# A change to a kernel

A Trainium2 kernel in raw Bass. Each change is traced through the code before it is run; then its result is given, and at the end why.

## The inputs

From the reference program:

~~~python
kernel_name = 'mk_decoder_postln_d1_seqx_r4_be1f2b'
~~~

The reference program's inputs, by name, type and shape:

~~~text
x: float32 [16, 128, 256]
ctx_1024: float32 [16, 128, 256]
L0_attn_Wq: float32 [256, 256]
L0_attn_bq: float32 [256]
L0_attn_Wk: float32 [256, 256]
L0_attn_bk: float32 [256]
L0_attn_Wv: float32 [256, 256]
L0_attn_bv: float32 [256]
L0_attn_Wo: float32 [256, 256]
L0_attn_bo: float32 [256]
L0_attn_ln_g: float32 [256]
L0_attn_ln_b: float32 [256]
L0_xattn_Wq: float32 [256, 256]
L0_xattn_bq: float32 [256]
L0_xattn_Wk: float32 [256, 256]
L0_xattn_bk: float32 [256]
L0_xattn_Wv: float32 [256, 256]
L0_xattn_bv: float32 [256]
L0_xattn_Wo: float32 [256, 256]
L0_xattn_bo: float32 [256]
L0_ffn_wg1: float32 [256, 64]
L0_ffn_bg1: float32 [64]
L0_ffn_wg2: float32 [64, 8]
L0_ffn_w_in: float32 [8, 256, 512]
L0_ffn_w_out: float32 [8, 512, 256]
~~~

## The kernel

This version passes the check below. Parts that the changes do not touch are left out, as marked.

~~~python
from contextlib import ExitStack
import numpy as np
import concourse.bass as bass
from concourse import mybir
f32 = mybir.dt.float32
f16 = mybir.dt.float16
bf16 = mybir.dt.bfloat16
ACT = mybir.ActivationFunctionType
ALU = mybir.AluOpType
AX = mybir.AxisListType
NB, S, D = 16, 128, 256
NH, DH = 16, 16
NE, HID, G = 8, 512, 64
P = 128
KC = D // P
HC = HID // P
WSCALE = 256.0
PSCALE = 64.0
EPS = 1e-5
GT = 4
HALVES = 2
TW = HALVES * P
MAXT = (2 * NB * S + NE * (TW - 1)) // TW
TR = 4
MAXI = -(-MAXT // TR)
MAXC = MAXI * TR * HALVES
SPARE = TW
MAGIC = 1.5 * 2 ** 23
CQV, CK, CO, CQ2, CK2, CV2, CO2 = 0, 512, 768, 1024, 1280, 1536, 1792
NPW = 2048
RQV, RO, RV2, RO2, NROW = 0, 512, 768, 1024, 1280
VK, VK2, VQ2, VG, VB, NVEC = 0, 2, 4, 6, 8, 10
def decoder_layer(nc, x, ctx, wpack, rows, vecs, wg1, bg1, wg2, w_in, w_out, out):
    x2d = nc.dram_tensor("x2d", (NB * S + SPARE, D), f32).ap()
    tokens = nc.dram_tensor("tokens", (NB * S + SPARE, D), f32).ap()
    es = ExitStack()
    with es:
        def sb(name, shape, dt=f32):
            return es.enter_context(nc.sbuf_tensor(name, shape, dt))
        def pair(name, shape, dt=f32):
            return [sb(f"{name}{i}", shape, dt) for i in range(2)]
        def sem(name):
            return es.enter_context(nc.semaphore(name))
# ... lines 44 to 48 left out
        neghalf = sb("neghalf", [P, NB])
# ... lines 50 to 57 left out
        X = pair("X", [P, D])
        C = pair("C", [P, D])
        XTh = pair("XTh", [P, KC, P], f16)
        XTl = pair("XTl", [P, KC, P], f16)
        QV = pair("QV", [P, 2 * D])
        qmax = pair("qmax", [P, NH])
        QS = pair("QS", [P, D])
        QE = pair("QE", [P, D])
        kmax = pair("kmax", [P, KC])
        knb = pair("knb", [P, KC])
        KE = pair("KE", [P, KC, P])
        ksum = pair("ksum", [P, KC])
        krec = pair("krec", [P, KC])
        QKT = pair("QKT", [P, 2 * KC, P])
        ST = pair("ST", [P, KC, P + 8])
        qrec = pair("qrec", [P, NH])
        ON = pair("ON", [P, D])
        OL = pair("OL", [P, D])
        OTh = pair("OTh", [P, KC, P], f16)
        OTl = pair("OTl", [P, KC, P], f16)
        XB = pair("XB", [P, D])
# ... lines 79 to 93 left out
        EW = sb("EW", [P, NE, 2, 2048], f16)
# ... lines 95 to 99 left out
        NM = pair("NM", [P, 2, 64], bf16)
        MT = pair("MT", [P, P], bf16)
        EX = pair("EX", [P, 4, P])
# ... lines 103 to 109 left out
        X2 = pair("X2", [P, D])
        rows_all = sb("rows_all", [P, NB, D])
        X2Th = pair("X2Th", [P, KC, P], f16)
        X2Tl = pair("X2Tl", [P, KC, P], f16)
        x_v = x.rearrange("(i p) s d -> i p s d", p=2)
        ctx_v = ctx.rearrange("(i p) s d -> i p s d", p=2)
        rows_v = rows_all[:].rearrange("q (i p) d -> q i p d", p=2)
        tokens_v = tokens[0:NB * S].rearrange("(i p s) d -> i p s d", p=2, s=S)
        x2d_v = x2d[0:NB * S].rearrange("(i p s) d -> i p s d", p=2, s=S)
        wg1_f = sb("wg1_f", [P, KC, G])
        wg1h = sb("wg1h", [P, KC, G], f16)
        wg1l = sb("wg1l", [P, KC, G], f16)
# ... lines 122 to 124 left out
        GG = scratch[0:G, 0:NB * P]
        GG_v = GG.rearrange("g (i p t) -> g i p t", p=2, t=P)
        L = sb("L", [P, NB, NE])
        lmax = sb("lmax", [P, NB])
        LE = sb("LE", [P, NB, NE])
        lsum = sb("lsum", [P, NB])
        lrec = sb("lrec", [P, NB])
        PR = sb("PR", [P, NB, NE])
        lower = sb("lower", [P, NE, NE])
        number = sb("number", [P, NB], mybir.dt.int32)
        number_f = sb("number_f", [P, NB])
        along_i = sb("along_i", [P, P], mybir.dt.int32)
        along = sb("along", [P, P])
        spare_i = sb("spare_i", [P, MAXI * TR, HALVES], mybir.dt.int32)
        spare_f = sb("spare_f", [P, MAXC])
        down8 = sb("down8", [P, NE])
        down8_i = sb("down8_i", [P, NE], mybir.dt.int32)
        before = sb("before", [P, P], f16)
        ones = sb("ones", [P, P], f16)
        blank = sb("blank", [P, HALVES, D])
        top = sb("top", [P, 2, NB])
        rest = sb("rest", [P, NB, NE])
        score = sb("score", [P, NB, NE])
# ... lines 148 to 151 left out
        over = sb("over", [P, NE, NB])
# ... lines 153 to 156 left out
        SL = sb("SL", [P, NB, NE])
        spick = sb("spick", [P, 2, NB, NE])
        slot_f = sb("slot_f", [P, 2, NB])
        column = sb("column", [P, 2, NB])
        place_in = sb("place_in", [P, 2, NB])
        odd_col = sb("odd_col", [P, 2, NB])
        shift = sb("shift", [P, 2, NB])
        table = sb("table", [P, MAXC])
        home = sb("home", [P, MAXC], mybir.dt.int32)
        gate = sb("gate", [P, MAXC])
        passed = sb("passed", [P, MAXI * TR, NE])
        texp_f = sb("texp_f", [P, MAXI * TR])
        texp = sb("texp", [P, MAXI * TR], mybir.dt.int32)
        EW_v = EW[:].rearrange("q e l (p n) -> q e l p n", p=2)
        EWF = [scratch[:, 2048 + 1024 * p:3072 + 1024 * p] for p in range(2)]
        TX = [sb(f"TX{k}", [P, HALVES, D]) for k in range(TR)]
        TXh = [t[:].bitcast(f16).rearrange("p (c t) -> p c t", c=KC) for t in (QS[0], QS[1])]
        TXl = [t[:].bitcast(f16).rearrange("p (c t) -> p c t", c=KC) for t in (XB[0], XB[1])]
        HF = [scratch[:, 1024 * k:1024 * k + 1024].rearrange("p (h t) -> p h t", h=HC) for k in range(2)]
        HH = [t[:].bitcast(f16).rearrange("p (h t) -> p h t", h=HC) for t in QV]
        HL = [t[:].rearrange("p j t -> p (j t)").bitcast(f16).rearrange("p (h t) -> p h t", h=HC) for t in EX]
        Y = [t[:].rearrange("p c t -> p (c t)").rearrange("p (f d) -> p f d", f=HALVES) for t in QKT]
        HOT = [t[:].rearrange("p k n -> p (k n)").bitcast(f32).rearrange("p (b t) -> p b t", b=NB) for t in (wh, wl)]
        COLS = rows_all[:].rearrange("p b d -> p (b d)")[:, 0:2 * NB * 2 * MAXC]\
            .rearrange("p (k b v c) -> p k b v c", k=2, b=NB, v=2)
        HOTC = scratch[:, 0:2 * NB * MAXC].rearrange("p (k b c) -> p k b c", k=2, b=NB)
        from_rows = [sb(f"from_rows{k}", [P, HALVES], mybir.dt.int32) for k in range(TR)]
        to_rows = [sb(f"to_rows{k}", [P, HALVES], mybir.dt.int32) for k in range(TR)]
        home_v = home[:].rearrange("q (i k f) -> q i k f", k=TR, f=HALVES)
        gate_v = gate[:].rearrange("q (i k f) -> q i k f", k=TR, f=HALVES)
        texp_v = texp[0:1, :].rearrange("q (i k) -> q i k", k=TR)
        fst = sb("fst", [P, NB, 6])
        fmv = sb("fmv", [P, NB, 2])
        fnm = sb("fnm", [P, NB])
        fve = sb("fve", [P, NB])
        frs = sb("frs", [P, NB])
        bank = [es.enter_context(nc.psum_tensor(f"bank{i}", [P, 512], f32)) for i in range(8)]
        def chunks(t, n, w=P):
            return t[:, 0:n * w].rearrange("p (c w) -> p c w", c=n)
        s_w_ld = [sem(f"s_w_ld{q}") for q in range(4)]
        s_rows_ld, s_vec_ld, s_g_ld = sem("s_rows_ld"), sem("s_vec_ld"), sem("s_g_ld")
        s_cst, s_cstb = sem("s_cst"), sem("s_cstb")
# ... lines 199 to 227 left out
        s_x2st = [sem(f"s_x2st{p}") for p in range(2)]
        s_gg, s_l_ps, s_lsb = sem("s_gg"), sem("s_l_ps"), sem("s_lsb")
        s_gh, s_gcp = sem("s_gh"), sem("s_gcp")
        s_ewld = [sem(f"s_ewld{q}") for q in range(2)]
        s_tok = [sem(f"s_tok{q}") for q in range(2)]
        s_cnt_sel = sem("s_cnt_sel")
        s_spare, s_cnt_ps, s_slot = sem("s_spare"), sem("s_cnt_ps"), sem("s_slot")
        s_from, s_to = sem("s_from"), sem("s_to")
        s_hot, s_cols, s_tab_ps, s_table = sem("s_hot"), sem("s_cols"), sem("s_tab_ps"), sem("s_table")
        s_tld = [[sem(f"s_tld{k}{f}") for f in range(HALVES)] for k in range(TR)]
        s_tT, s_tTh, s_tTl = sem("s_tT"), sem("s_tTh"), sem("s_tTl")
        s_y, s_texp = sem("s_y"), sem("s_texp")
        s_yld4 = [sem(f"s_yld{g}") for g in range(NB // GT)]
        s_blank = sem("s_blank")
        s_ewh, s_ewl, s_up, s_hf = sem("s_ewh"), sem("s_ewl"), sem("s_up"), sem("s_hf")
        s_hh, s_hl, s_dn, s_accs = sem("s_hh"), sem("s_hl"), sem("s_dn"), [sem(f"s_acc{f}") for f in range(HALVES)]
        s_acc0, s_acc1 = s_accs
        s_fbs, s_fmv, s_fve, s_frs = sem("s_fbs"), sem("s_fmv"), sem("s_fve"), sem("s_frs")
        s_fy, s_outs = sem("s_fy"), sem("s_outs")
        SC_BANK, NAT_BANK = (6, 0, 1, 5), (4, 5, 3, 7)
        def past(row, back):
            return not isinstance(row, int) or row >= back
        def split3(pe, dst, a_h, a_l, b_h, b_l, n=KC):
            for c in range(n):
                for i, (a, b) in enumerate(((a_h, b_h), (a_h, b_l), (a_l, b_h))):
                    last = pe.matmul(dst, a(c), b(c), start=(c == 0 and i == 0), stop=(c == n - 1 and i == 2))
            return last
        def within(t):
            return not isinstance(t, int) or t < MAXT
        def upto(n):
            return min(n, NB) if isinstance(n, int) else n
        def pipeline(eng, order, emit):
            steps = [(word[:-2], int(word[-1])) for word in order.split()]
            def iteration(half, odd, live):
                for step, lag in steps:
                    if lag in live:
                        at = odd - lag
                        emit(step, 2 * half + at, at % 2, half + at // 2)
            def peeled(i):
                iteration(i // 2, i % 2, [lag for lag in range(5) if 0 <= i - lag < NB])
            for i in range(6):
                peeled(i)
            with eng.Fori(3, NB // 2) as half:
                for odd in range(2):
                    iteration(half, odd, range(5))
            for i in range(NB, NB + 4):
                peeled(i)
        block = es.enter_context(nc.Block())
        @block.sync
        def _(sp):
            sp.dma_start(vec[:], vecs).then_inc(s_vec_ld, 16)
            for q in range(4):
                sp.dma_start(stage[:, :, 512 * q:512 * q + 512], wpack[:, :, 512 * q:512 * q + 512])\
                  .then_inc(s_w_ld[q], 16)
                if q == 0:
                    sp.dma_start(rowb[:], rows.partition_broadcast(P)).then_inc(s_rows_ld, 16)
            sp.dma_start(wg1_f[:], wg1).then_inc(s_g_ld, 16)
            sp.dma_start(bg1_c[:], bg1).then_inc(s_g_ld, 16)
            sp.dma_start(wg2_f[:], wg2).then_inc(s_g_ld, 16)
            sp.wait_ge(s_blank, 2)
            for dst in (x2d, tokens):
                sp.dma_start(dst[NB * S:NB * S + SPARE, :].rearrange("(f s) d -> s f d", f=HALVES), blank[:])\
                  .then_inc(s_spare, 16)
            def expert_part(e, p, piece):
                if piece >= 2:
                    sp.wait_ge(s_ewl, piece - 1)
                sp.dma_start(EWF[p].rearrange("p (k n) -> p k n", k=(KC, HC)[p]), (w_in, w_out)[p][e])\
                  .then_inc(s_ewld[p], 16)
            def emit(step, b, p, half):
                if step == "load":
                    if past(b, 2):
                        sp.wait_ge(s_xb, b - 1)
                    if past(b, 2):
                        sp.wait_ge(s_xT, b - 1)
                    sp.dma_start(X[p][:], x_v[half, p]).then_inc(s_xld[p], 16)
                    if past(b, 2):
                        sp.wait_ge(s_cT, b - 1)
                    sp.dma_start(C[p][:], ctx_v[half, p]).then_inc(s_cld[p], 16)
                if step == "weights" and isinstance(b, int) and b in (2, 3):
                    sp.wait_ge(s_wsp_l, 4 * KC + 1)
                    expert_part(0, p, p)
                if step == "weights" and not isinstance(b, int):
                    sp.wait_ge(s_ewl, b - 5)
                    sp.dma_start(EWF[p].rearrange("p (k n) -> p k n", k=(KC, HC)[p]), (w_in, w_out)[p][half - 2])\
                      .then_inc(s_ewld[p], 16)
                if step == "keep":
                    sp.wait_ge(s_x2, b + 1)
                    sp.dma_start(tokens_v[half, p], X2[p][:]).then_inc(s_tok[p], 16)
                    sp.dma_start(x2d_v[half, p], X2[p][:]).then_inc(s_x2st[p], 16)
            pipeline(sp, "load/0 weights/0 keep/3", emit)
            for piece in range(12, 2 * NE):
                expert_part(piece // 2, piece % 2, piece)
            sp.wait_ge(s_acc0, 16 * MAXT)
            sp.wait_ge(s_acc1, 16 * MAXT)
            for g in range(NB // GT):
                sp.dma_start(rows_all[:, GT * g:GT * g + GT, :],
                             tokens[0:NB * S].rearrange("(b s) d -> s b d", s=S)[:, GT * g:GT * g + GT, :])\
                  .then_inc(s_yld4[g], 16)
            for g in range(NB // GT):
                sp.wait_ge(s_fy, GT * (g + 1))
                sp.dma_start(out.rearrange("b p d -> p b d")[:, GT * g:GT * g + GT, :],
                             rows_all[:, GT * g:GT * g + GT, :]).then_inc(s_outs, 16)
            sp.wait_ge(s_outs, 16 * (NB // GT))
        @block.gpsimd
        def _(pool):
            pool.memset(ident[:], 0.0).then_inc(s_cst, 1)
            pool.memset(identb[:], 0.0).then_inc(s_cst, 1)
            pool.memset(blockmask[:], 1.0).then_inc(s_cst, 1)
            pool.memset(pick[:], 0.0).then_inc(s_cst, 1)
            pool.memset(lower[:], 1.0).then_inc(s_cst, 1)
            pool.memset(neghalf[:], -0.5).then_inc(s_cst, 1)
            for p in range(2):
                pool.memset(NM[p][:], 0.0).then_inc(s_cst, 1)
                pool.memset(V2[p][:], 1.0).then_inc(s_cst, 1)
            pool.memset(before[:], 1.0).then_inc(s_cst, 1)
            pool.memset(ones[:], 1.0).then_inc(s_cst, 1)
            pool.memset(selh[:], 0.0).then_inc(s_blank, 1)
            pool.memset(blank[:], 0.0).then_inc(s_blank, 1)
            pool.iota(number[:], [[P, NB]], base=0, channel_multiplier=1).then_inc(s_cst, 1)
            pool.iota(along_i[:], [[1, P]], base=0, channel_multiplier=0).then_inc(s_cst, 1)
            pool.iota(spare_i[:], [[0, MAXI * TR], [P, HALVES]], base=NB * S, channel_multiplier=1).then_inc(s_cst, 1)
            pool.iota(down8_i[:], [[-1, NE]], base=NE, channel_multiplier=0).then_inc(s_cst, 1)
            pool.wait_ge(s_cst, 16)
            for t in (ident, identb):
                pool.affine_select(out=t[:], in_=t[:], compare_op=ALU.not_equal, fill=1.0, base=0,
                                   pattern=[[-1, P]], channel_multiplier=1).then_inc(s_cstb, 1)
            bm = blockmask[:].rearrange("p (g d) -> p g d", g=8)
            pool.affine_select(out=bm, in_=bm, compare_op=ALU.is_ge, fill=0.0, base=0,
                               pattern=[[-DH, 8], [0, DH]], channel_multiplier=1).then_inc(s_cstb, 1)
            pool.wait_ge(s_cstb, 3)
            pool.affine_select(out=bm, in_=bm, compare_op=ALU.is_ge, fill=0.0, base=DH - 1,
                               pattern=[[DH, 8], [0, DH]], channel_multiplier=-1).then_inc(s_cstb, 1)
            for q in range(2):
                pool.affine_select(out=pick[:], in_=pick[:], compare_op=ALU.not_equal, fill=1.0, base=-64 * q,
                                   pattern=[[-1, 8], [0, P]], channel_multiplier=1).then_inc(s_cstb, 1)
                pool.wait_ge(s_cstb, 5 + q)
            pool.affine_select(out=before[:], in_=before[:], compare_op=ALU.is_ge, fill=0.0, base=-1,
                               pattern=[[1, P]], channel_multiplier=-1).then_inc(s_cstb, 1)
            pool.affine_select(out=lower[:], in_=lower[:], compare_op=ALU.is_ge, fill=0.0, base=-1,
                               pattern=[[1, NE], [-1, NE]], channel_multiplier=0).then_inc(s_cstb, 1)
            def norm(n, p, b, src, dst, signal):
                pool.wait_ge(s_ve[n], b + 1)
                pool.tensor_tensor(rstd[n][p][:], veps[n][p][:], neghalf[:, 0:1], ALU.pow).then_inc(s_rs[n], 1)
                pool.wait_ge(s_cstb, 8)
                pool.wait_ge(s_nm[n], b + 1)
                pool.wait_ge(s_rs[n], b + 1)
                pool.tensor_scalar(dst, src, nmu[n][p][:], rstd[n][p][:], ALU.add, ALU.mult).then_inc(signal, 1)
            def emit(step, b, p, half):
# ... lines 376 to 410 left out
                if step == "norm2":
                    if past(b, 2):
                        pool.wait_ge(s_x2T, b - 1)
                    if past(b, 2):
                        pool.wait_ge(s_x2st[p], 8 * b - 8 * p)
                    if past(b, 2):
                        pool.wait_ge(s_tok[p], 8 * b - 8 * p)
                    norm(2, p, b, R2[p][:], X2[p][:], s_x2)
            pipeline(pool, "xb/0 exl3/2 qs/0 norm0/0 exl0/1 norm2/3 exl1/1 norm1/0 x1b/0 exl2/1", emit)
            def gather(i, k):
                if past(i, 1):
                    pool.wait_ge(s_tT, TR * (i - 1) + k + 1)
                pool.tensor_copy(from_rows[k][:], home_v[:, i, k, :]).then_inc(s_from, 1)
                pool.wait_ge(s_from, TR * i + k + 1)
                for f in range(HALVES):
                    pool.nop(nofuse=True)
                    pool.indirect_dma_start(TX[k][:, f, :], None, x2d,
                                            bass.IndirectOffsetOnAxis(ap=from_rows[k][:, f:f + 1], axis=0))\
                        .then_inc(s_tld[k][f], 16)
            def add_up(i, k):
                t = TR * i + k
                pool.wait_ge(s_y, 2 * t + 2)
                if past(t, 1):
                    pool.wait_ge(s_acc0, 16 * t)
                if past(t, 1):
                    pool.wait_ge(s_acc1, 16 * t)
                pool.tensor_copy(to_rows[k % 2][:], home_v[:, i, k, :]).then_inc(s_to, 1)
                pool.wait_ge(s_to, t + 1)
                for f in range(HALVES):
                    pool.nop(nofuse=True)
                    pool.indirect_dma_start(tokens, bass.IndirectOffsetOnAxis(ap=to_rows[k % 2][:, f:f + 1], axis=0),
                                            Y[k % 2][:, f, :], None, compute_op=ALU.add).then_inc(s_accs[f], 16)
            pool.wait_ge(s_spare, 32)
            for p in range(2):
                pool.wait_ge(s_x2st[p], 8 * NB)
                pool.wait_ge(s_tok[p], 8 * NB)
            pool.wait_ge(s_table, 2)
            for k in range(TR):
                gather(0, k)
            def tiles(i):
                for k in range(TR):
                    gather(i + 1, k)
                    add_up(i, k)
            tiles(0)
            with pool.Fori(1, MAXI - 2) as i:
                tiles(i)
            for i in range(MAXI - 2, MAXI):
                for k in range(TR):
                    if TR * (i + 1) + k < MAXT:
                        gather(i + 1, k)
                    if TR * i + k < MAXT:
                        add_up(i, k)
            for g in range(NB // GT):
                pool.wait_ge(s_fve, g + 1)
                pool.tensor_tensor(frs[:, GT * g:GT * g + GT], fve[:, GT * g:GT * g + GT],
                                   neghalf[:, 0:GT], ALU.pow).then_inc(s_frs, 1)
        @block.scalar
        def _(act):
            for q in range(4):
# ... lines 470 to 472 left out
                act.activation(wh[:, :, 512 * q:512 * q + 512], stage[:, :, 512 * q:512 * q + 512],
                               ACT.Copy, scale=PSCALE).then_inc(s_wsp_h, 1)
            def gate_hidden(g):
                act.wait_ge(s_gcp, 4 * g + 4)
                act.activation(GG[:, 512 * g:512 * g + 512], GG[:, 512 * g:512 * g + 512], ACT.Gelu,
                               bias=bg1_c[:], scale=1.0 / WSCALE).then_inc(s_gg, 1)
            def copy(dst, src, signal):
                act.activation(dst, src, ACT.Copy).then_inc(signal, 1)
            def emit(step, b, p, half):
                if step == "XTh":
                    act.wait_ge(s_xT, b + 1)
# ... lines 484 to 585 left out
            for piece in range(10, 2 * NE):
                e, p = piece // 2, piece % 2
                act.wait_ge(s_ewld[p], 16 * e + 16)
                act.activation(EW_v[:, e, 0, p, :], EWF[p], ACT.Copy, scale=WSCALE).then_inc(s_ewh, 1)
            def tile_high(t, k):
                act.wait_ge(s_tT, t + 1)
                if past(t, 2):
                    act.wait_ge(s_up, t - 1)
                copy(TXh[k % 2][:], bank[6 + k % 2][:, :].rearrange("p (c t) -> p c t", c=KC), s_tTh)
            def hidden(t, k):
                act.wait_ge(s_up, t + 1)
                if past(t, 2):
                    act.wait_ge(s_hl, 2 * (t - 1))
                for g in range(2):
                    act.activation(HF[k % 2][:, 2 * g:2 * g + 2, :],
                                   bank[2 * (k % 2) + g][:, :].rearrange("p (h t) -> p h t", h=2),
                                   ACT.Gelu, scale=1.0 / WSCALE).then_inc(s_hf, 1)
            def gated(i, k):
                t = TR * i + k
                act.wait_ge(s_dn, t + 1)
                if past(t, 2):
                    act.wait_ge(s_acc0, 16 * (t - 1))
                if past(t, 2):
                    act.wait_ge(s_acc1, 16 * (t - 1))
                for f in range(HALVES):
                    act.activation(Y[k % 2][:, f, :], bank[4 + k % 2][:, f * D:(f + 1) * D], ACT.Copy,
                                   scale=gate_v[:, i, k, f:f + 1]).then_inc(s_y, 1)
            act.wait_ge(s_table, 2)
            tile_high(0, 0)
            tile_high(1, 1)
            hidden(0, 0)
            def tiles(i, n=TR):
                for k in range(n):
                    if within(TR * i + k + 2):
                        tile_high(TR * i + k + 2, k + 2)
                    if within(TR * i + k + 1):
                        hidden(TR * i + k + 1, k + 1)
                    gated(i, k)
            tiles(0)
            with act.Fori(1, MAXI - 1) as i:
                tiles(i)
            tiles(MAXI - 1, MAXT - TR * (MAXI - 1))
        @block.vector
        def _(dve):
            chain = [0]
            def small(op):
                chain[0] += 1
                op.then_inc(s_prep, 1)
                dve.wait_ge(s_prep, chain[0])
# ... lines 635 to 638 left out
            def weights_low(q):
                dve.wait_ge(s_wsp_h, q + 1)
                cols = slice(512 * q, 512 * q + 512)
                for c in range(KC):
                    dve.scalar_tensor_tensor(wl[:, c, cols], stage[:, c, cols], PSCALE, wh[:, c, cols],
                                             ALU.mult, ALU.subtract).then_inc(s_wsp_l, 1)
            weights_low(0)
            dve.wait_ge(s_bo_ps, 1)
# ... lines 647 to 649 left out
            for c in range(KC):
                dve.tensor_scalar(stage[:, c, CO:CO + D], stage[:, c, CO:CO + D], vec[:, VG + c:VG + c + 1],
                                  None, ALU.mult).then_inc(s_wo_fold, 1)
            dve.wait_ge(s_cstb, 8)
            small(dve.tensor_tensor(mask4[:], blockmask[:, 0:P // 2:DH], blockmask[:, P // 2:P:DH], ALU.add))
            for p in range(2):
                for c in range(KC):
                    small(dve.tensor_copy(ST[p][:, c, P:P + 8], blockmask[:, 0:P:DH]))
            small(dve.tensor_copy(number_f[:], number[:]))
            small(dve.tensor_copy(along[:], along_i[:]))
            small(dve.tensor_copy(spare_f[:], spare_i[:].rearrange("p t f -> p (t f)")))
            small(dve.tensor_copy(down8[:], down8_i[:]))
            small(dve.tensor_scalar(bq2s[:], vec[:, VQ2:VQ2 + KC], PSCALE, None, ALU.mult))
            small(dve.tensor_scalar(bk2s[:], vec[:, VK2:VK2 + KC], PSCALE, None, ALU.mult))
# ... lines 664 to 667 left out
            dve.scalar_tensor_tensor(wg1l[:], wg1_f[:], WSCALE, wg1h[:], ALU.mult, ALU.subtract)\
               .then_inc(s_wsp_l, 1)
            def low(dst, src, high, high_done, signal, row):
                dve.wait_ge(high_done, row + 1)
                dve.tensor_tensor(dst, src, high, ALU.subtract).then_inc(signal, 1)
            def stats(n, p, b, src, ready, parts=1):
                dve.wait_ge(ready, parts * b + parts)
                dve.bn_stats(bst[n][p][:], src).then_inc(s_bs[n], 1)
                dve.wait_ge(s_cstb, 8)
                dve.wait_ge(s_bs[n], b + 1)
                dve.bn_aggr(mv[n][p][:], bst[n][p][:]).then_inc(s_mv[n], 1)
                dve.wait_ge(s_mv[n], b + 1)
                if past(b, 2):
                    dve.wait_ge((s_ln0, s_x1, s_x2)[n], b - 1)
                dve.tensor_scalar(veps[n][p][:], mv[n][p][:, 1:2], EPS, None, ALU.add).then_inc(s_ve[n], 1)
                dve.tensor_scalar(nmu[n][p][:], mv[n][p][:, 0:1], -1.0, None, ALU.mult).then_inc(s_nm[n], 1)
# ... lines 684 to 853 left out
            small(dve.tensor_scalar(column[:], column[:], MAGIC, None, ALU.add))
            small(dve.tensor_scalar(column[:], column[:], MAGIC, None, ALU.subtract))
            dve.scalar_tensor_tensor(place_in[:], column[:], -float(P), slot_f[:], ALU.mult, ALU.add).then_inc(s_slot, 1)
            small(dve.tensor_scalar(odd_col[:], column[:], 0.5, -0.25, ALU.mult, ALU.add))
            small(dve.tensor_scalar(odd_col[:], odd_col[:], MAGIC, None, ALU.add))
            small(dve.tensor_scalar(odd_col[:], odd_col[:], MAGIC, None, ALU.subtract))
            small(dve.scalar_tensor_tensor(odd_col[:], odd_col[:], -2.0, column[:], ALU.mult, ALU.add))
            dve.wait_ge(s_slot, 1)
            small(dve.scalar_tensor_tensor(shift[:], odd_col[:], -float(P), place_in[:], ALU.mult, ALU.subtract))
            small(dve.scalar_tensor_tensor(shift[:], shift[:], -float(NB * S),
                                           number_f[:].unsqueeze(1).to_broadcast([P, 2, NB]), ALU.add, ALU.add))
            small(dve.tensor_scalar(top[:], top[:], 1.0 / WSCALE, None, ALU.mult))
            dve.wait_ge(s_ao2, NB)
            dve.wait_ge(s_gg, 4)
# ... lines 868 to 896 left out
            def tile_low(t, k):
                dve.wait_ge(s_tTh, t + 1)
                if past(t, 2):
                    dve.wait_ge(s_up, t - 1)
                dve.tensor_tensor(TXl[k % 2][:], bank[6 + k % 2][:, :].rearrange("p (c t) -> p c t", c=KC),
                                  TXh[k % 2][:], ALU.subtract).then_inc(s_tTl, 1)
            def split_hidden(t, k):
                for g in range(2):
                    part = slice(2 * g, 2 * g + 2)
                    dve.wait_ge(s_cstb, 8)
                    dve.wait_ge(s_hf, 2 * t + g + 1)
                    if past(t, 2):
                        dve.wait_ge(s_dn, t - 1)
                    dve.tensor_copy(HH[k % 2][:, part, :], HF[k % 2][:, part, :]).then_inc(s_hh, 1)
                    dve.wait_ge(s_hh, 2 * t + g + 1)
                    dve.tensor_tensor(HL[k % 2][:, part, :], HF[k % 2][:, part, :], HH[k % 2][:, part, :], ALU.subtract)\
                       .then_inc(s_hl, 1)
            tile_low(0, 0)
            tile_low(1, 1)
            split_hidden(0, 0)
            def tiles(i, n=TR):
                for k in range(n):
                    if within(TR * i + k + 2):
                        tile_low(TR * i + k + 2, k + 2)
                    if within(TR * i + k + 1):
                        split_hidden(TR * i + k + 1, k + 1)
            tiles(0)
            with dve.Fori(1, MAXI - 1) as i:
                tiles(i)
            tiles(MAXI - 1, MAXT - TR * (MAXI - 1))
            for g in range(NB // GT):
                rows4 = range(GT * g, GT * g + GT)
                for b in rows4:
                    if b % GT == 0:
                        dve.wait_ge(s_yld4[g], 16)
                    dve.bn_stats(fst[:, b, :], rows_all[:, b, :]).then_inc(s_fbs, 1)
                for b in rows4:
                    dve.wait_ge(s_fbs, b + 1)
                    dve.bn_aggr(fmv[:, b, :], fst[:, b, :]).then_inc(s_fmv, 1)
                dve.wait_ge(s_fmv, GT * (g + 1))
                dve.tensor_scalar(fve[:, GT * g:GT * g + GT], fmv[:, GT * g:GT * g + GT, 1], EPS, None, ALU.add)\
                   .then_inc(s_fve, 1)
            for b in range(NB):
                if b % GT == 0:
                    dve.wait_ge(s_frs, b // GT + 1)
                dve.tensor_scalar(rows_all[:, b, :], rows_all[:, b, :], fmv[:, b, 0:1], frs[:, b:b + 1],
                                  ALU.subtract, ALU.mult).then_inc(s_fy, 1)
        @block.tensor
        def _(pe):
            pe.wait_ge(s_w_ld[1], 16)
# ... lines 947 to 953 left out
            def w(t, col, width):
                return lambda c: t[:, c, col:col + width]
            def feature_major(dst, col, th, tl, signal):
                for f in range(KC):
                    last = split3(pe, dst[:, f * P:(f + 1) * P],
                                  w(wh, col + f * P, P), w(wl, col + f * P, P),
                                  lambda c: th[:, c, :], lambda c: tl[:, c, :])
                last.then_inc(signal, 1)
            def token_major(dst, col, width, th, tl, signal):
                split3(pe, dst, lambda c: th[:, c, :], lambda c: tl[:, c, :],
                       w(wh, col, width), w(wl, col, width)).then_inc(signal, 1)
            def turn(dst, src, n, signal):
                for c in range(n):
                    last = pe.transpose(dst[:, c * P:(c + 1) * P], src(c), ident[:])
                last.then_inc(signal, 1)
            def gate_logits(g):
                pe.wait_ge(s_exh, 4 * NB)
                pe.wait_ge(s_gg, g + 1)
                for b in range(4 * g, 4 * g + 4):
                    last = pe.matmul(bank[0][:, b * NE:(b + 1) * NE], GG[:, b * P:(b + 1) * P], wg2_f[:],
                                     start=True, stop=True)
                last.then_inc(s_l_ps, 1)
# ... lines 976 to 1141 left out
            def tile_turn(i, k):
                t = TR * i + k
                for f in range(HALVES):
                    pe.wait_ge(s_tld[k][f], 16 * i + 16)
                if past(t, 2):
                    pe.wait_ge(s_tTl, t - 1)
                for f in range(HALVES):
                    for c in range(KC):
                        last = pe.transpose(bank[6 + k % 2][:, c * TW + f * P:c * TW + (f + 1) * P],
                                            TX[k][:, f, c * P:(c + 1) * P], ident[:])
                last.then_inc(s_tT, 1)
            def expert_of(i, k):
                return pe.value_load(texp_v[:, i + k // TR, k % TR:k % TR + 1], min_val=0, max_val=NE - 1)
            def up(t, k, e):
                pe.wait_ge(s_tTl, t + 1)
                if past(t, 2):
                    pe.wait_ge(s_hf, 2 * (t - 1))
                wi_h, wi_l = (EW_v[:, e, lo, 0, :].rearrange("p (k h) -> p k h", k=KC) for lo in range(2))
                for h in range(HC):
                    last = split3(pe, bank[2 * (k % 2) + h // 2][:, h % 2 * TW:(h % 2 + 1) * TW],
                                  lambda c: wi_h[:, c, h * P:(h + 1) * P], lambda c: wi_l[:, c, h * P:(h + 1) * P],
                                  lambda c: TXh[k % 2][:, c, :], lambda c: TXl[k % 2][:, c, :])
                last.then_inc(s_up, 1)
# ... lines 1165 to 1186 left out
            def tiles(i, n=TR):
                e, e_next = expert_of(i, 0), expert_of(i, 1)
                for k in range(n):
                    if within(TR * i + k + 2):
                        tile_turn(i + (k + 2) // TR, (k + 2) % TR)
                    if within(TR * i + k + 1):
                        up(TR * i + k + 1, k + 1, e_next)
                    e, e_next = e_next, down(TR * i + k, k, e, (i, k + 2) if k + 1 < n else None)
# ... lines 1195 to 1198 left out
def kernel(**inputs):
# ... lines 1200 to 1202 left out
    def chunked(m):
        return m.reshape(-1, P, m.shape[-1]).transpose(1, 0, 2)
    order = ["attn_Wq", "attn_Wv", "attn_Wk", "attn_Wo", "xattn_Wq", "xattn_Wk", "xattn_Wv", "xattn_Wo"]
# ... lines 1206 to 1223 left out
    args = [nc.dram_tensor(k, v.shape, mybir.dt.from_np(v.dtype), kind="ExternalInput").ap()
            for k, v in arrays.items()]
    out = nc.dram_tensor("out", (NB, S, D), f32, kind="ExternalOutput").ap()
# ... lines 1227 to 1230 left out
~~~

## The check

Each version is built for the chip and then run in the instruction-level simulator with its race detector on. The run must end, and the outputs must be finite and agree with the reference within bounds. A version can fail by a data race, a semaphore race, a deadlock, NaN or inf, wrong values, a read of memory that it has not written, or a refusal by the build. The simulator fills memory that was never written with NaN and refuses most reads of bytes that still belong to an earlier tile.

## Change 1, to the kernel above

~~~diff
--- before.py
+++ after.py
@@ -24,15 +24,15 @@
 TR = 4
 MAXI = -(-MAXT // TR)
 MAXC = MAXI * TR * HALVES
-SPARE = TW
+SPARE = MAXC * P
 MAGIC = 1.5 * 2 ** 23
 CQV, CK, CO, CQ2, CK2, CV2, CO2 = 0, 512, 768, 1024, 1280, 1536, 1792
 NPW = 2048
 RQV, RO, RV2, RO2, NROW = 0, 512, 768, 1024, 1280
 VK, VK2, VQ2, VG, VB, NVEC = 0, 2, 4, 6, 8, 10
 def decoder_layer(nc, x, ctx, wpack, rows, vecs, wg1, bg1, wg2, w_in, w_out, out):
-    x2d = nc.dram_tensor("x2d", (NB * S + SPARE, D), f32).ap()
-    tokens = nc.dram_tensor("tokens", (NB * S + SPARE, D), f32).ap()
+    x2d = nc.dram_tensor("x2d", (2 * NB * S + SPARE, D), f32).ap()
+    parts = nc.dram_tensor("parts", (2 * NB * S + SPARE, D), f32).ap()
     es = ExitStack()
     with es:
         def sb(name, shape, dt=f32):
@@ -114,8 +114,8 @@
         x_v = x.rearrange("(i p) s d -> i p s d", p=2)
         ctx_v = ctx.rearrange("(i p) s d -> i p s d", p=2)
         rows_v = rows_all[:].rearrange("q (i p) d -> q i p d", p=2)
-        tokens_v = tokens[0:NB * S].rearrange("(i p s) d -> i p s d", p=2, s=S)
-        x2d_v = x2d[0:NB * S].rearrange("(i p s) d -> i p s d", p=2, s=S)
+        spare_v = x2d[2 * NB * S:2 * NB * S + SPARE].rearrange("(i p f s) d -> i p s f d", p=2, f=MAXC // NB, s=S)
+        x2d_v = [x2d[k * NB * S:(k + 1) * NB * S].rearrange("(i p s) d -> i p s d", p=2, s=S) for k in range(2)]
         wg1_f = sb("wg1_f", [P, KC, G])
         wg1h = sb("wg1h", [P, KC, G], f16)
         wg1l = sb("wg1l", [P, KC, G], f16)
@@ -131,17 +131,17 @@
         lrec = sb("lrec", [P, NB])
         PR = sb("PR", [P, NB, NE])
         lower = sb("lower", [P, NE, NE])
-        number = sb("number", [P, NB], mybir.dt.int32)
-        number_f = sb("number_f", [P, NB])
+        number = sb("number", [P, 2, NB], mybir.dt.int32)
+        number_f = sb("number_f", [P, 2, NB])
         along_i = sb("along_i", [P, P], mybir.dt.int32)
         along = sb("along", [P, P])
-        spare_i = sb("spare_i", [P, MAXI * TR, HALVES], mybir.dt.int32)
+        spare_i = sb("spare_i", [P, MAXC], mybir.dt.int32)
         spare_f = sb("spare_f", [P, MAXC])
         down8 = sb("down8", [P, NE])
         down8_i = sb("down8_i", [P, NE], mybir.dt.int32)
         before = sb("before", [P, P], f16)
         ones = sb("ones", [P, P], f16)
-        blank = sb("blank", [P, HALVES, D])
+        blank = sb("blank", [P, D])
         top = sb("top", [P, 2, NB])
         rest = sb("rest", [P, NB, NE])
         score = sb("score", [P, NB, NE])
@@ -159,7 +159,6 @@
         slot_f = sb("slot_f", [P, 2, NB])
         column = sb("column", [P, 2, NB])
         place_in = sb("place_in", [P, 2, NB])
-        odd_col = sb("odd_col", [P, 2, NB])
         shift = sb("shift", [P, 2, NB])
         table = sb("table", [P, MAXC])
         home = sb("home", [P, MAXC], mybir.dt.int32)
@@ -168,6 +167,8 @@
         texp_f = sb("texp_f", [P, MAXI * TR])
         texp = sb("texp", [P, MAXI * TR], mybir.dt.int32)
         EW_v = EW[:].rearrange("q e l (p n) -> q e l p n", p=2)
+        PT = [EW[:, 2 * k:2 * k + 2, :, :].rearrange("q e l n -> q (e l n)").bitcast(f32)
+              .rearrange("q (b d) -> q b d", b=NB) for k in range(2)]
         EWF = [scratch[:, 2048 + 1024 * p:3072 + 1024 * p] for p in range(2)]
         TX = [sb(f"TX{k}", [P, HALVES, D]) for k in range(TR)]
         TXh = [t[:].bitcast(f16).rearrange("p (c t) -> p c t", c=KC) for t in (QS[0], QS[1])]
@@ -180,9 +181,6 @@
         COLS = rows_all[:].rearrange("p b d -> p (b d)")[:, 0:2 * NB * 2 * MAXC]\
             .rearrange("p (k b v c) -> p k b v c", k=2, b=NB, v=2)
         HOTC = scratch[:, 0:2 * NB * MAXC].rearrange("p (k b c) -> p k b c", k=2, b=NB)
-        from_rows = [sb(f"from_rows{k}", [P, HALVES], mybir.dt.int32) for k in range(TR)]
-        to_rows = [sb(f"to_rows{k}", [P, HALVES], mybir.dt.int32) for k in range(TR)]
-        home_v = home[:].rearrange("q (i k f) -> q i k f", k=TR, f=HALVES)
         gate_v = gate[:].rearrange("q (i k f) -> q i k f", k=TR, f=HALVES)
         texp_v = texp[0:1, :].rearrange("q (i k) -> q i k", k=TR)
         fst = sb("fst", [P, NB, 6])
@@ -229,21 +227,21 @@
         s_gg, s_l_ps, s_lsb = sem("s_gg"), sem("s_l_ps"), sem("s_lsb")
         s_gh, s_gcp = sem("s_gh"), sem("s_gcp")
         s_ewld = [sem(f"s_ewld{q}") for q in range(2)]
-        s_tok = [sem(f"s_tok{q}") for q in range(2)]
         s_cnt_sel = sem("s_cnt_sel")
         s_spare, s_cnt_ps, s_slot = sem("s_spare"), sem("s_cnt_ps"), sem("s_slot")
-        s_from, s_to = sem("s_from"), sem("s_to")
+        s_x2ld = sem("s_x2ld")
         s_hot, s_cols, s_tab_ps, s_table = sem("s_hot"), sem("s_cols"), sem("s_tab_ps"), sem("s_table")
         s_tld = [[sem(f"s_tld{k}{f}") for f in range(HALVES)] for k in range(TR)]
         s_tT, s_tTh, s_tTl = sem("s_tT"), sem("s_tTh"), sem("s_tTl")
         s_y, s_texp = sem("s_y"), sem("s_texp")
-        s_yld4 = [sem(f"s_yld{g}") for g in range(NB // GT)]
+        s_yld = [sem(f"s_yld{g}") for g in range(NB // GT)]
         s_blank = sem("s_blank")
         s_ewh, s_ewl, s_up, s_hf = sem("s_ewh"), sem("s_ewl"), sem("s_up"), sem("s_hf")
-        s_hh, s_hl, s_dn, s_accs = sem("s_hh"), sem("s_hl"), sem("s_dn"), [sem(f"s_acc{f}") for f in range(HALVES)]
-        s_acc0, s_acc1 = s_accs
-        s_fbs, s_fmv, s_fve, s_frs = sem("s_fbs"), sem("s_fmv"), sem("s_fve"), sem("s_frs")
+        s_hh, s_hl, s_dn = sem("s_hh"), sem("s_hl"), sem("s_dn")
+        s_put = [[sem(f"s_put{k}{f}") for f in range(HALVES)] for k in range(2)]
+        s_fst, s_fve, s_frs = sem("s_fst"), sem("s_fve"), sem("s_frs")
         s_fy, s_outs = sem("s_fy"), sem("s_outs")
+        s_fs0, s_fnm = sem("s_fs0"), sem("s_fnm")
         SC_BANK, NAT_BANK = (6, 0, 1, 5), (4, 5, 3, 7)
         def past(row, back):
             return not isinstance(row, int) or row >= back
@@ -285,9 +283,6 @@
             sp.dma_start(bg1_c[:], bg1).then_inc(s_g_ld, 16)
             sp.dma_start(wg2_f[:], wg2).then_inc(s_g_ld, 16)
             sp.wait_ge(s_blank, 2)
-            for dst in (x2d, tokens):
-                sp.dma_start(dst[NB * S:NB * S + SPARE, :].rearrange("(f s) d -> s f d", f=HALVES), blank[:])\
-                  .then_inc(s_spare, 16)
             def expert_part(e, p, piece):
                 if piece >= 2:
                     sp.wait_ge(s_ewl, piece - 1)
@@ -312,17 +307,27 @@
                       .then_inc(s_ewld[p], 16)
                 if step == "keep":
                     sp.wait_ge(s_x2, b + 1)
-                    sp.dma_start(tokens_v[half, p], X2[p][:]).then_inc(s_tok[p], 16)
-                    sp.dma_start(x2d_v[half, p], X2[p][:]).then_inc(s_x2st[p], 16)
+                    sp.dma_start(spare_v[half, p], blank[:].unsqueeze(1).to_broadcast([P, MAXC // NB, D])).then_inc(s_spare, 16)
+                    sp.dma_start(x2d_v[0][half, p], X2[p][:]).then_inc(s_x2st[p], 16)
+                    sp.dma_start(x2d_v[1][half, p], X2[p][:]).then_inc(s_x2st[p], 16)
             pipeline(sp, "load/0 weights/0 keep/3", emit)
             for piece in range(12, 2 * NE):
                 expert_part(piece // 2, piece % 2, piece)
-            sp.wait_ge(s_acc0, 16 * MAXT)
-            sp.wait_ge(s_acc1, 16 * MAXT)
+            sp.wait_ge(s_tab_ps, 1)
+            sp.wait_ge(s_x2st[0], 16 * NB)
+            sp.wait_ge(s_x2st[1], 16 * NB)
             for g in range(NB // GT):
                 sp.dma_start(rows_all[:, GT * g:GT * g + GT, :],
-                             tokens[0:NB * S].rearrange("(b s) d -> s b d", s=S)[:, GT * g:GT * g + GT, :])\
-                  .then_inc(s_yld4[g], 16)
+                             x2d[0:NB * S].rearrange("(b s) d -> s b d", s=S)[:, GT * g:GT * g + GT, :])\
+                  .then_inc(s_x2ld, 16)
+            for f in range(HALVES):
+                sp.wait_ge(s_put[0][f], 16 * ((MAXT + 1) // 2))
+                sp.wait_ge(s_put[1][f], 16 * (MAXT // 2))
+            for g in range(NB // GT):
+                for k in range(2):
+                    sp.dma_start(PT[k][:, GT * g:GT * g + GT, :],
+                                 parts[k * NB * S:(k + 1) * NB * S].rearrange("(b s) d -> s b d", s=S)
+                                 [:, GT * g:GT * g + GT, :]).then_inc(s_yld[g], 16)
             for g in range(NB // GT):
                 sp.wait_ge(s_fy, GT * (g + 1))
                 sp.dma_start(out.rearrange("b p d -> p b d")[:, GT * g:GT * g + GT, :],
@@ -343,9 +348,9 @@
             pool.memset(ones[:], 1.0).then_inc(s_cst, 1)
             pool.memset(selh[:], 0.0).then_inc(s_blank, 1)
             pool.memset(blank[:], 0.0).then_inc(s_blank, 1)
-            pool.iota(number[:], [[P, NB]], base=0, channel_multiplier=1).then_inc(s_cst, 1)
+            pool.iota(number[:].rearrange("q k b -> q (k b)"), [[P, 2 * NB]], base=0, channel_multiplier=1).then_inc(s_cst, 1)
             pool.iota(along_i[:], [[1, P]], base=0, channel_multiplier=0).then_inc(s_cst, 1)
-            pool.iota(spare_i[:], [[0, MAXI * TR], [P, HALVES]], base=NB * S, channel_multiplier=1).then_inc(s_cst, 1)
+            pool.iota(spare_i[:], [[P, MAXC]], base=2 * NB * S, channel_multiplier=1).then_inc(s_cst, 1)
             pool.iota(down8_i[:], [[-1, NE]], base=NE, channel_multiplier=0).then_inc(s_cst, 1)
             pool.wait_ge(s_cst, 16)
             for t in (ident, identb):
@@ -412,58 +417,45 @@
                     if past(b, 2):
                         pool.wait_ge(s_x2T, b - 1)
                     if past(b, 2):
-                        pool.wait_ge(s_x2st[p], 8 * b - 8 * p)
-                    if past(b, 2):
-                        pool.wait_ge(s_tok[p], 8 * b - 8 * p)
+                        pool.wait_ge(s_x2st[p], 16 * b - 16 * p)
                     norm(2, p, b, R2[p][:], X2[p][:], s_x2)
             pipeline(pool, "xb/0 exl3/2 qs/0 norm0/0 exl0/1 norm2/3 exl1/1 norm1/0 x1b/0 exl2/1", emit)
-            def gather(i, k):
-                if past(i, 1):
-                    pool.wait_ge(s_tT, TR * (i - 1) + k + 1)
-                pool.tensor_copy(from_rows[k][:], home_v[:, i, k, :]).then_inc(s_from, 1)
-                pool.wait_ge(s_from, TR * i + k + 1)
+            def gather(t):
+                if t >= TR:
+                    pool.wait_ge(s_tT, t - TR + 1)
                 for f in range(HALVES):
                     pool.nop(nofuse=True)
-                    pool.indirect_dma_start(TX[k][:, f, :], None, x2d,
-                                            bass.IndirectOffsetOnAxis(ap=from_rows[k][:, f:f + 1], axis=0))\
-                        .then_inc(s_tld[k][f], 16)
-            def add_up(i, k):
-                t = TR * i + k
+                    pool.indirect_dma_start(TX[t % TR][:, f, :], None, x2d,
+                                            bass.IndirectOffsetOnAxis(ap=home[:, HALVES * t + f:HALVES * t + f + 1], axis=0))\
+                        .then_inc(s_tld[t % TR][f], 16)
+            def put(t):
                 pool.wait_ge(s_y, 2 * t + 2)
-                if past(t, 1):
-                    pool.wait_ge(s_acc0, 16 * t)
-                if past(t, 1):
-                    pool.wait_ge(s_acc1, 16 * t)
-                pool.tensor_copy(to_rows[k % 2][:], home_v[:, i, k, :]).then_inc(s_to, 1)
-                pool.wait_ge(s_to, t + 1)
                 for f in range(HALVES):
                     pool.nop(nofuse=True)
-                    pool.indirect_dma_start(tokens, bass.IndirectOffsetOnAxis(ap=to_rows[k % 2][:, f:f + 1], axis=0),
-                                            Y[k % 2][:, f, :], None, compute_op=ALU.add).then_inc(s_accs[f], 16)
-            pool.wait_ge(s_spare, 32)
+                    pool.indirect_dma_start(parts, bass.IndirectOffsetOnAxis(ap=home[:, HALVES * t + f:HALVES * t + f + 1], axis=0),
+                                            Y[t % 2][:, f, :], None).then_inc(s_put[t % 2][f], 16)
+            pool.wait_ge(s_spare, 16 * NB)
             for p in range(2):
-                pool.wait_ge(s_x2st[p], 8 * NB)
-                pool.wait_ge(s_tok[p], 8 * NB)
+                pool.wait_ge(s_x2st[p], 16 * NB)
             pool.wait_ge(s_table, 2)
-            for k in range(TR):
-                gather(0, k)
-            def tiles(i):
-                for k in range(TR):
-                    gather(i + 1, k)
-                    add_up(i, k)
-            tiles(0)
-            with pool.Fori(1, MAXI - 2) as i:
-                tiles(i)
-            for i in range(MAXI - 2, MAXI):
-                for k in range(TR):
-                    if TR * (i + 1) + k < MAXT:
-                        gather(i + 1, k)
-                    if TR * i + k < MAXT:
-                        add_up(i, k)
+            for t in range(TR):
+                gather(t)
+            for t in range(MAXT):
+                if t + TR < MAXT:
+                    gather(t + TR)
+                put(t)
             for g in range(NB // GT):
-                pool.wait_ge(s_fve, g + 1)
-                pool.tensor_tensor(frs[:, GT * g:GT * g + GT], fve[:, GT * g:GT * g + GT],
-                                   neghalf[:, 0:GT], ALU.pow).then_inc(s_frs, 1)
+                rows4 = slice(GT * g, GT * g + GT)
+                pool.wait_ge(s_x2ld, 16 * (NB // GT))
+                pool.wait_ge(s_yld[g], 32)
+                pool.tensor_tensor(rows_all[:, rows4, :], rows_all[:, rows4, :], PT[0][:, rows4, :], ALU.add)\
+                    .then_inc(s_fs0, 1)
+                if g >= 1:
+                    pool.wait_ge(s_fve, g)
+                    pool.tensor_tensor(frs[:, GT * g - GT:GT * g], fve[:, GT * g - GT:GT * g],
+                                       neghalf[:, 0:GT], ALU.pow).then_inc(s_frs, 1)
+            pool.wait_ge(s_fve, NB // GT)
+            pool.tensor_tensor(frs[:, NB - GT:NB], fve[:, NB - GT:NB], neghalf[:, 0:GT], ALU.pow).then_inc(s_frs, 1)
         @block.scalar
         def _(act):
             for q in range(4):
@@ -604,9 +596,9 @@
                 t = TR * i + k
                 act.wait_ge(s_dn, t + 1)
                 if past(t, 2):
-                    act.wait_ge(s_acc0, 16 * (t - 1))
+                    act.wait_ge(s_put[k % 2][0], 16 * (TR // 2 * i + k // 2))
                 if past(t, 2):
-                    act.wait_ge(s_acc1, 16 * (t - 1))
+                    act.wait_ge(s_put[k % 2][1], 16 * (TR // 2 * i + k // 2))
                 for f in range(HALVES):
                     act.activation(Y[k % 2][:, f, :], bank[4 + k % 2][:, f * D:(f + 1) * D], ACT.Copy,
                                    scale=gate_v[:, i, k, f:f + 1]).then_inc(s_y, 1)
@@ -625,6 +617,11 @@
             with act.Fori(1, MAXI - 1) as i:
                 tiles(i)
             tiles(MAXI - 1, MAXT - TR * (MAXI - 1))
+            for b in range(NB):
+                if b % GT == 0:
+                    act.wait_ge(s_fnm, b // GT + 1)
+                act.activation(rows_all[:, b, :], rows_all[:, b, :], ACT.Identity, scale=frs[:, b:b + 1],
+                               bias=fnm[:, b:b + 1]).then_inc(s_fy, 1)
         @block.vector
         def _(dve):
             chain = [0]
@@ -657,7 +654,7 @@
                     small(dve.tensor_copy(ST[p][:, c, P:P + 8], blockmask[:, 0:P:DH]))
             small(dve.tensor_copy(number_f[:], number[:]))
             small(dve.tensor_copy(along[:], along_i[:]))
-            small(dve.tensor_copy(spare_f[:], spare_i[:].rearrange("p t f -> p (t f)")))
+            small(dve.tensor_copy(spare_f[:], spare_i[:]))
             small(dve.tensor_copy(down8[:], down8_i[:]))
             small(dve.tensor_scalar(bq2s[:], vec[:, VQ2:VQ2 + KC], PSCALE, None, ALU.mult))
             small(dve.tensor_scalar(bk2s[:], vec[:, VK2:VK2 + KC], PSCALE, None, ALU.mult))
@@ -854,14 +851,8 @@
             small(dve.tensor_scalar(column[:], column[:], MAGIC, None, ALU.add))
             small(dve.tensor_scalar(column[:], column[:], MAGIC, None, ALU.subtract))
             dve.scalar_tensor_tensor(place_in[:], column[:], -float(P), slot_f[:], ALU.mult, ALU.add).then_inc(s_slot, 1)
-            small(dve.tensor_scalar(odd_col[:], column[:], 0.5, -0.25, ALU.mult, ALU.add))
-            small(dve.tensor_scalar(odd_col[:], odd_col[:], MAGIC, None, ALU.add))
-            small(dve.tensor_scalar(odd_col[:], odd_col[:], MAGIC, None, ALU.subtract))
-            small(dve.scalar_tensor_tensor(odd_col[:], odd_col[:], -2.0, column[:], ALU.mult, ALU.add))
+            small(dve.scalar_tensor_tensor(shift[:], number_f[:], -float(2 * NB * S), slot_f[:], ALU.add, ALU.subtract))
             dve.wait_ge(s_slot, 1)
-            small(dve.scalar_tensor_tensor(shift[:], odd_col[:], -float(P), place_in[:], ALU.mult, ALU.subtract))
-            small(dve.scalar_tensor_tensor(shift[:], shift[:], -float(NB * S),
-                                           number_f[:].unsqueeze(1).to_broadcast([P, 2, NB]), ALU.add, ALU.add))
             small(dve.tensor_scalar(top[:], top[:], 1.0 / WSCALE, None, ALU.mult))
             dve.wait_ge(s_ao2, NB)
             dve.wait_ge(s_gg, 4)
@@ -924,23 +915,25 @@
             with dve.Fori(1, MAXI - 1) as i:
                 tiles(i)
             tiles(MAXI - 1, MAXT - TR * (MAXI - 1))
+            def shift_rows(g):
+                rows4 = slice(GT * g, GT * g + GT)
+                dve.wait_ge(s_frs, g + 1)
+                dve.scalar_tensor_tensor(fnm[:, rows4], fmv[:, rows4, 0], -1.0, frs[:, rows4], ALU.mult, ALU.mult)\
+                   .then_inc(s_fnm, 1)
             for g in range(NB // GT):
-                rows4 = range(GT * g, GT * g + GT)
-                for b in rows4:
-                    if b % GT == 0:
-                        dve.wait_ge(s_yld4[g], 16)
-                    dve.bn_stats(fst[:, b, :], rows_all[:, b, :]).then_inc(s_fbs, 1)
-                for b in rows4:
-                    dve.wait_ge(s_fbs, b + 1)
-                    dve.bn_aggr(fmv[:, b, :], fst[:, b, :]).then_inc(s_fmv, 1)
-                dve.wait_ge(s_fmv, GT * (g + 1))
-                dve.tensor_scalar(fve[:, GT * g:GT * g + GT], fmv[:, GT * g:GT * g + GT, 1], EPS, None, ALU.add)\
-                   .then_inc(s_fve, 1)
-            for b in range(NB):
-                if b % GT == 0:
-                    dve.wait_ge(s_frs, b // GT + 1)
-                dve.tensor_scalar(rows_all[:, b, :], rows_all[:, b, :], fmv[:, b, 0:1], frs[:, b:b + 1],
-                                  ALU.subtract, ALU.mult).then_inc(s_fy, 1)
+                rows4 = slice(GT * g, GT * g + GT)
+                dve.wait_ge(s_fs0, g + 1)
+                small(dve.tensor_tensor(rows_all[:, rows4, :], rows_all[:, rows4, :], PT[1][:, rows4, :], ALU.add))
+                for b in range(GT * g, GT * g + GT):
+                    dve.bn_stats(fst[:, b, :], rows_all[:, b, :]).then_inc(s_fst, 1)
+                for b in range(GT * g, GT * g + GT):
+                    dve.wait_ge(s_fst, 2 * GT * g + b % GT + 1)
+                    dve.bn_aggr(fmv[:, b, :], fst[:, b, :]).then_inc(s_fst, 1)
+                dve.wait_ge(s_fst, 2 * GT * (g + 1))
+                dve.tensor_scalar(fve[:, rows4], fmv[:, rows4, 1], EPS, None, ALU.add).then_inc(s_fve, 1)
+                if g >= 1:
+                    shift_rows(g - 1)
+            shift_rows(NB // GT - 1)
         @block.tensor
         def _(pe):
             pe.wait_ge(s_w_ld[1], 16)
~~~

### Trace

1. Hunks in order.
   - `SPARE = MAXC * P`; `x2d` grows and `parts` replaces `tokens`, both with `2 * NB * S + SPARE` rows.
   - `spare_v` is new; `x2d_v` becomes two views. `number`, `number_f`, `spare_i` and `blank` are reshaped; `odd_col`, `from_rows`, `to_rows` and `home_v` go.
   - `PT` aliases EW. Out: `s_tok`, `s_from`, `s_to`, `s_accs`, `s_fbs`, `s_fmv`. In: `s_x2ld`, `s_put`, `s_fst`, `s_fs0`, `s_fnm`.
   - SP: spare zeroing moves into "keep", X2 is stored twice, `rows_all` is loaded early and PT late.
   - Pool: unrolled gather/put, offsets straight from `home`, new tail add.
   - ACT: `s_put` waits and an Identity tail. DVE: new `shift`, new statistics tail.

2. Sizes. MAXT = (4096 + 2040) // 256 = 23, MAXI = 6, MAXC = 48, SPARE = 6144. Both DRAM tensors have 10240 rows. `spare_v` divides 6144 by 2·3·128, giving i = 8; `spare_v[half, p]` is [128, 3, 256], and `blank[:].unsqueeze(1).to_broadcast([P, MAXC // NB, D])` has that shape. Sixteen stores cover rows 4096 to 10239 exactly. The destination names each element once, and the Trainium skill's DMA page lets a source repeat. `sp.wait_ge(s_blank, 2)` still precedes them.

3. Does the new index arithmetic give the right rows? `number` is p + 128·(16k + b), row k·2048 + b·128 + p, matching `x2d_v[k]`. `spare_i` is 4096 + 128c + p. With slot = 128c + p, as `place_in` shows by slot − 128·column, `shift` = number − 4096 − slot, and the sum with spare is number. Unused places keep 4096 + 128c + p, distinct and below 10240. Magnitudes stay near 10239; COLS and HOT are f32, so integers this small are exact as stored. The application of `shift` to the table is left out and unchanged. Shapes [P,2,NB] agree, and `number_f` was finished by `small`.

4. `s_x2st[p]`: two stores per block give 32. For b = 2, p = 0 the wait is 32; b = 3, p = 1: 48 − 16 = 32; b = 14: 224 = 7·32; b = 15: 224. The total is 256 = `16 * NB`. Each wait demands every increment issued so far, so partial DMA completions cannot stand in. `s_spare` is waited only at 256, its full total.

5. `s_cst` still gets 12 memsets plus 4 iotas = 16. The blank memset stays on `s_blank`, so the wait of 16 holds.

6. Gather: t = 0..3 have no wait; t = 4 waits `s_tT` 1, t = 22 waits 19, which frees TX[t % 4]. Removing the tensor_copy removes its `s_from` wait, but `home` is covered by `pool.wait_ge(s_table, 2)` and not written again in the printed lines. Offset operands are [P,1] int32 SBUF columns, the same form as before. Highest column is 2·22 + 1 = 45 of 48.

7. Put: could scatters collide without the old `s_acc` ordering? Each slot names a distinct row of `parts`, and there is no accumulate. All 4096 token-choice rows lie in tiles 0..22, since MAXT bounds the padded tiles, so every row read later is written. Two halves of one old tile were unordered too, so disjoint indirect rows are nothing new.

8. Y reuse: ACT for t = 4i + k waits 16·(2i + k//2) on `s_put[k % 2]`. t = 2 waits 16 (put 0); t = 9 waits 64 (puts 1,3,5,7); t = 22 waits 176 (eleven puts). Put t + 2 needs `s_y`, which follows that wait, so only one DMA per semaphore is in flight. SP's final waits, 192 and 176, are 12 and 11 puts. They match.

9. PT: EW[:, 2k:2k+2] is 8192 f16 = 4096 f32 = 16·256, experts 0–1 and 2–3. Is PE still reading those weights? SP loads after all `s_put`; each put follows `s_y`, which follows `s_dn`, and matmuls complete in program order by the Trainium skill's TensorE page. The earlier EW splits end before they are consumed. `down` is partly left out, but `s_dn` is what `gated` waits on. Closed.

10. Early `rows_all` load: COLS occupies 3072 of its 4096 floats. SP waits `s_tab_ps` 1 and both `s_x2st` at 256. Whether value 1 marks the last table matmul rests on left-out lines; the name and the single table suggest it. Nothing printed contradicts it, and the load no longer waits for the tiles, so this is the narrowest new access.

11. Tail, Pool against DVE. Pool waits `s_x2ld` 64 and `s_yld[g]` 32, both full totals, and adds PT[0]. Pool issues fs0 1, fs0 2, then waits `s_fve` 1; DVE group 0 needs only fs0 1. DVE group 1 needs fs0 2, then `shift_rows(0)` needs `s_frs` 1, available after fve 1. Group 2 on Pool gives fs0 3 before waiting fve 2. Last: Pool waits fve 4, DVE waits frs 4. No cycle. Operands are SBUF f32, legal on GpSimd.

12. `s_fst` mixes stats and aggregates. In group 0 the stats make 1..4; aggregate b waits b + 1. Could aggregate 0's increment satisfy the wait for 2 in place of stats 1? That aggregate is issued behind all four stats, and the Trainium skill's PSUM page calls the VectorE queue strict FIFO; its increment is the fifth. Group 1 waits 9..12, and group end waits are 8, 16, 24, 32. The removed `s_fmv` wait is replaced by `2 * GT * (g + 1)`. The PT[1] add goes through `small`, so bn_stats reads landed data.

13. ACT tail: Identity computes frs·x + fnm, with fnm = −mean·frs, equal to (x − mean)·frs. `s_fnm` follows the DVE wait on `s_frs` and the completed stats, ordering the in-place write after the bn_stats reads. `fnm` is an existing [P, NB] tensor written first by `shift_rows`. `s_fy` reaches 16, now all from ACT; SP waits 4, 8, 12, 16.

14. SBUF shrinks: `blank` loses 1024 B, `number` and `number_f` gain 128 B together, `odd_col` and the row lists go. The semaphore count: eight removed (two `s_tok`, two `s_acc`, `s_from`, `s_to`, `s_fbs`, `s_fmv`), eight added (`s_x2ld`, four `s_put`, `s_fst`, `s_fs0`, `s_fnm`).

15. Weighing: indices, counts, aliasing and tail order all close. The riskiest new access is the early DMA into `rows_all` over COLS, closed by `sp.wait_ge(s_tab_ps, 1)` as far as the printed lines go. A race there would be the likeliest failure; the forecast is a pass.

Verdict before the run: it passes the check (chance of passing: 82 in 100).

### Result

The version passed the check. It also gave the right result on a Trainium2 chip.

## Why change 1 passed

A near version failed with a data race:

~~~text
RaceCondition: Single-core race (core 0)
WRITE(parts) without proper synchronization with prior op WRITE(parts) that updates s_put10 to 16, but this WRITE only waited on s_put10 >= 0. Both are SDMA packets (numbered per (queue, engine) ring, over the whole run, in the order their producers registered them): prior is packet #14 on SWDGE queue 0 (qPoolDynamic) engine 8; current is packet #18 on SWDGE queue 0 (qPoolDynamic) engine 8: same ring (engine 8), but no packet from #14 up to (not including) #18 carries DMB or WB, and a bit on the later packet itself orders nothing before it. Remedy: DMB or WB on the earlier packet (or one betwe [cut]
[cut]
~~~

From that version to this one (the hunks that bear on the fault; 7 others are left out):

~~~diff
--- before.py
+++ after.py
@@ -25,5 +25,5 @@
 MAXI = -(-MAXT // TR)
 MAXC = MAXI * TR * HALVES
-SPARE = TW
+SPARE = MAXC * P
 MAGIC = 1.5 * 2 ** 23
 CQV, CK, CO, CQ2, CK2, CV2, CO2 = 0, 512, 768, 1024, 1280, 1536, 1792
@@ -135,5 +136,5 @@
         along_i = sb("along_i", [P, P], mybir.dt.int32)
         along = sb("along", [P, P])
-        spare_i = sb("spare_i", [P, MAXI * TR, HALVES], mybir.dt.int32)
+        spare_i = sb("spare_i", [P, MAXC], mybir.dt.int32)
         spare_f = sb("spare_f", [P, MAXC])
         down8 = sb("down8", [P, NE])
@@ -352,5 +351,5 @@
             pool.iota(number[:].rearrange("q k b -> q (k b)"), [[P, 2 * NB]], base=0, channel_multiplier=1).then_inc(s_cst, 1)
             pool.iota(along_i[:], [[1, P]], base=0, channel_multiplier=0).then_inc(s_cst, 1)
-            pool.iota(spare_i[:], [[0, MAXI * TR], [P, HALVES]], base=2 * NB * S, channel_multiplier=1).then_inc(s_cst, 1)
+            pool.iota(spare_i[:], [[P, MAXC]], base=2 * NB * S, channel_multiplier=1).then_inc(s_cst, 1)
             pool.iota(down8_i[:], [[-1, NE]], base=NE, channel_multiplier=0).then_inc(s_cst, 1)
             pool.wait_ge(s_cst, 16)
@@ -853,12 +852,6 @@
             small(dve.tensor_scalar(column[:], column[:], MAGIC, None, ALU.subtract))
             dve.scalar_tensor_tensor(place_in[:], column[:], -float(P), slot_f[:], ALU.mult, ALU.add).then_inc(s_slot, 1)
-            small(dve.tensor_scalar(odd_col[:], column[:], 0.5, -0.25, ALU.mult, ALU.add))
-            small(dve.tensor_scalar(odd_col[:], odd_col[:], MAGIC, None, ALU.add))
-            small(dve.tensor_scalar(odd_col[:], odd_col[:], MAGIC, None, ALU.subtract))
-            small(dve.scalar_tensor_tensor(odd_col[:], odd_col[:], -2.0, column[:], ALU.mult, ALU.add))
+            small(dve.scalar_tensor_tensor(shift[:], number_f[:], -float(2 * NB * S), slot_f[:], ALU.add, ALU.subtract))
             dve.wait_ge(s_slot, 1)
-            small(dve.scalar_tensor_tensor(shift[:], odd_col[:], -float(P), place_in[:], ALU.mult, ALU.subtract))
-            small(dve.scalar_tensor_tensor(shift[:], shift[:], -float(2 * NB * S),
-                                           number_f[:], ALU.add, ALU.add))
             small(dve.tensor_scalar(top[:], top[:], 1.0 / WSCALE, None, ALU.mult))
             dve.wait_ge(s_ao2, NB)
~~~

The easiest place to break is the plain scatter to `parts`. The old `add_up` waited for `s_acc0` and `s_acc1` at `16 * t`, so one tile's writes landed before the next tile's. `put(t)` waits only on `s_y`, and the reuse of Y ties tile t to tile t - 2, so neighbouring tiles can be in flight together. That is sound only if no row is named twice. Real slots get `number`, which is unique. Unused slots keep `spare_i`, now `[[P, MAXC]], base=2 * NB * S`: row 4096 + 128c + p, one row per slot, with `SPARE = MAXC * P` = 6144 rows behind it. The new `shift` line subtracts the same 4096 and the slot.

The near version had `[[0, MAXI * TR], [P, HALVES]]`: only 256 spare rows, the same ones for every tile. Its message names two writes of `parts`; the earlier one raises `s_put10` to 16 and the later waited for 0. That is tile 1, half 0, and likely tile 2, half 0, which share spare rows wherever both have an unused slot in one partition. The message states the rule: the same ring orders no two writes without a barrier. The DMA skill page agrees. The two halves of a tile never shared spare rows, and the `s_acc` waits protected the original.

The trace in hindsight. The forecast was right. Step 3 ("Unused places keep 4096 + 128c + p, distinct") with step 7 ("Each slot names a distinct row") decided it, and that is what the near version lacked. The recounted numbers hold: 6144 spare rows, 256 for `s_spare` and for each `s_x2st`, 192 and 176 for the puts, column 45 of 48, `s_cst` 16, eight semaphores each way. Step 3 took the use of `shift` in the table from left-out lines, step 9 took `s_dn`, and step 10 guessed what `s_tab_ps` at 1 marks. The result settles the doubt of step 10 for the checker, and the chip's right result agrees with it. Step 7's remark on the old halves proves little alone; the distinct rows carry it.

To carry over. When the waits between successive indirect scatters are dropped, check that every index, padding slots included, names a row no other in-flight scatter names; the row iota's pattern and the size of the spare region show it.
